# A change to a kernel

A Trainium2 kernel in raw Bass. Each change is traced through the code before it is run; then its result is given, and at the end why.

## The inputs

The reference program's inputs, by name, type and shape:

~~~text
x: float32 [16, 56, 128]
ctx_1024: float32 [16, 1500, 128]
fside_SxS2_0: float32 [56, 1500]
L0_attn_Wq: float32 [128, 128]
L0_attn_Wk: float32 [128, 128]
L0_attn_Wv: float32 [128, 128]
L0_attn_Wo: float32 [128, 128]
L0_xattn_W_q: float32 [128, 1024]
L0_xattn_W_k: float32 [128, 1024]
L0_xattn_W_v: float32 [128, 1024]
L0_xattn_W_out: float32 [1024, 128]
L0_xattn_b_out: float32 [128]
L0_ffn_gate_w: float32 [128, 8]
L0_ffn_w1: float32 [8, 128, 512]
L0_ffn_w2: float32 [8, 512, 128]
L1_attn_wq_c: float32 [128]
L1_attn_wq_b: float32 [128]
L1_attn_wk_c: float32 [128]
L1_attn_wk_b: float32 [128]
L1_attn_wv_c: float32 [128]
L1_attn_wv_b: float32 [128]
L1_attn_wo_c: float32 [128]
L1_attn_wo_b: float32 [128]
L1_xattn_W_q: float32 [128, 128]
L1_xattn_b_q: float32 [128]
L1_xattn_W_k: float32 [128, 128]
L1_xattn_b_k: float32 [128]
L1_xattn_W_v: float32 [128, 128]
L1_xattn_b_v: float32 [128]
L1_xattn_W_o: float32 [128, 128]
L1_xattn_b_o: float32 [128]
L1_ffn_Wg: float32 [128, 8]
L1_ffn_bg: float32 [8]
L1_ffn_Wt: float32 [128, 1]
L1_ffn_bt: float32 [1]
L1_ffn_W1: float32 [8, 128, 512]
L1_ffn_b1: float32 [8, 512]
L1_ffn_W2: float32 [8, 512, 128]
L1_ffn_b2: float32 [8, 128]
~~~

## The kernel

This version passes the check below. Parts that the changes do not touch are left out, as marked.

~~~python
import math
import numpy as np
import concourse.bass as bass
from concourse import mybir
from contextlib import ExitStack
B, S, D = 16, 56, 128
NTOK = B * S
HALF = NTOK // 2
QTOK = NTOK // 4
HB = B // 2
NH = 16
HQ = NH * S
# ... lines 13 to 18 left out
KB = 500
NKB = S2 // KB
E = 8
# ... lines 22 to 29 left out
GA = 4
QUAD = 4 * HD
WCOLS = E + 1
HL_COLS = 12 * S2 + 3 * HQ
KROWS = 3 * QUAD + 2
# ... lines 35 to 39 left out
def decoder_kernel(nc, t, out):
    fp32, fp32r = mybir.dt.float32, mybir.dt.float32r
    ALU, ACT, AX = mybir.AluOpType, mybir.ActivationFunctionType, mybir.AxisListType.X
    ctx = ExitStack()
    with ctx:
# ... lines 45 to 49 left out
        ones = sb("ones", [128, 128])
# ... lines 51 to 70 left out
        X = sb("X", [128, NTOK])
# ... lines 72 to 76 left out
        part_max = sb("part_max", [128, 2, NKB])
# ... lines 78 to 80 left out
        row_inv = sb("row_inv", [128, 2 * GA])
# ... lines 82 to 127 left out
        sm = [carve(128, NH * 64).rearrange("p (a h s) -> p a h s", a=2, h=8) for i in range(2)]
        sm_T = [carve(128, 8 * 128).rearrange("p (g t) -> p g t", g=8) for i in range(2)]
        sm_max = [carve(128, NH).rearrange("p (a h) -> p a h", a=2) for i in range(2)]
# ... lines 131 to 163 left out
        XC, SQ, XN = (prob1[:, i * NTOK:(i + 1) * NTOK] for i in range(3))
# ... lines 165 to 174 left out
        PS = ctx.enter_context(nc.psum_tensor("PS", [128, 8, 512], fp32))
# ... lines 176 to 193 left out
        names = ("q v qkv vcopy kset vset scores sub exp tr trc pv norm out").split()
# ... lines 195 to 197 left out
        names = "q scores mx exp tr trc pv idiag inv invc norm out qh trh kspl vspl qp qpa qpd".split()
# ... lines 199 to 201 left out
        names = ("wqrep qp qhi qlo qset ones kmm khi klo stack vmm vev mxmm mx nmsplit nmtr nmcopy nmrow "
                 "sc exp pv padd sum norm wo out").split()
# ... lines 204 to 208 left out
        class Chain:
            def __init__(self):
                self.count = 0
            def link(self, eng, ins):
                ins.then_inc(dve_step, 1)
                self.count = self.count + 1
                eng.wait_ge(dve_step, self.count)
        def hold_clock(count):
            for i in range(count):
                nc.tensor.matmul(PS[:, 7, 0:HALF], mean_w[:, :], half_of(X, i % 2), start=True, stop=True)
        def norm_tensor(pe, n, between=None):
            if n == 0:
                pe.wait_ge(ld_x, 16)
                pe.wait_ge(consts_set, 1)
            else:
                pe.wait_ge(x_ready, n)
            for h in range(2):
                nc.tensor.matmul(PS[:, h, 0:HALF], mean_w[:, :], half_of(X, h), start=True, stop=True)\
                    .then_inc(ln_mean, 1)
            if between:
                between()
            else:
                hold_clock(2)
            for h in range(2):
                pe.wait_ge(ln_squared, 2 * n + h + 1)
                for j in range(2 * h, 2 * h + 2):
                    mm = nc.tensor.matmul(PS[32 * j:32 * j + 32, 2, 0:QTOK], mean_w[:, 0:32],
                                          SQ[:, j * QTOK:(j + 1) * QTOK], start=True, stop=True)
            mm.then_inc(ln_var, 1)
            hold_clock(3)
            pe.wait_ge(ln_inv, n + 1)
            for j in range(4):
                mm = nc.tensor.matmul(PS[:, j, 0:QTOK], ones[32 * j:32 * j + 1, :],
                                      ln_scale[32 * j:32 * j + 1, :], start=True, stop=True)
            mm.then_inc(ln_spread, 1)
            hold_clock(2)
        def norm_scalar(act, n):
            for h in range(2):
                act.wait_ge(ln_centred, 2 * n + h + 1)
                nc.scalar.activation(half_of(SQ, h), half_of(XC, h), ACT.Square).then_inc(ln_squared, 1)
            act.wait_ge(ln_var, n + 1)
            nc.scalar.activation(ln_scale, PS[:, 2, 0:QTOK], ACT.Sqrt, bias=eps[:, 0:1]).then_inc(ln_std, 1)
            nc.scalar.preload_act_table(ACT.Exp)
        def norm_vector(dve, n):
            for h in range(2):
                dve.wait_ge(ln_mean, 2 * n + h + 1)
                nc.vector.tensor_tensor(half_of(XC, h), half_of(X, h), PS[:, h, 0:HALF], ALU.subtract)\
                    .then_inc(ln_centred, 1)
            dve.wait_ge(ln_std, n + 1)
            nc.vector.reciprocal(ln_scale, ln_scale).then_inc(ln_inv, 1)
            dve.wait_ge(ln_spread, n + 1)
            for h in range(2):
                nc.vector.tensor_tensor(half_of(XN, h).rearrange("p (a t) -> p a t", a=2),
                                        half_of(XC, h).rearrange("p (a t) -> p a t", a=2),
                                        PS[:, 2 * h:2 * h + 2, 0:QTOK], ALU.mult).then_inc(xn_ready, 1)
        def wait_past(eng, signal, b, back):
            if not isinstance(b, int) or b >= back:
                eng.wait_ge(signal, b - (back - 1))
        def self_tensor(pe, l, n):
            m = sa[l]
            if l == 0:
                pe.wait_ge(ld_sa, 16 * SA_LOADS)
            else:
                pe.wait_ge(ld_sa1, 16 * 4)
            for h in range(2):
                pe.wait_ge(xn_ready, 2 * n + h + 1)
                for w in range(2):
                    mm = nc.tensor.matmul(PS[:, 2 * h + w, 0:HALF], sa_w[:, w, :], half_of(XN, h),
                                          start=True, stop=True)
                    if h == 1:
                        mm.then_inc(m["q"], 1)
            if l == 1:
                pe.wait_ge(la["khi"], 3)
                pe.wait_ge(la["klo"], 3)
            for b in range(B):
                for r in (slice(0, 64), slice(64, 128)):
                    mm = nc.tensor.matmul(PS[r, 4 + b // 4, (b % 4) * 128:(b % 4 + 1) * 128],
                                          XN_pad[:, b * S:b * S + 64], sa_w[:, 2, :], start=True, stop=True)
                if b % 4 == 3:
                    mm.then_inc(m["v"], 1)
            def scores(p):
                pe.wait_ge(m["kset"], p + 1)
                if p >= 2:
                    pe.wait_ge(m["sub"], p - 1)
                else:
                    pe.wait_ge(m["qkv"], 2)
                for b in range(2):
                    for a in range(2):
                        r = slice(64 * a, 64 * a + 64)
                        at = (2 * p + b) * S
                        mm = nc.tensor.matmul(PS[64 * b:64 * b + 64, 2 * (p % 2) + a, 0:8 * S], q_all[r, at:at + 64],
                                              k_heads[p % 2][r, b, :, :].rearrange("p h s -> p (h s)"),
                                              start=True, stop=True)
                mm.then_inc(m["scores"], 1)
            def turn(p):
                pe.wait_ge(m["exp"], p + 1)
                for a in range(2):
                    if p:
                        pe.wait_ge(m["trc"], 2 * p - 1 + a)
                    else:
                        pe.wait_ge(m["vcopy"], a + 1)
                    for g in range(4):
                        mm = nc.tensor.transpose(PS[:, 4 + a, g * 128:(g + 1) * 128],
                                                 sm[p % 2][:, a, 2 * g:2 * g + 2, :].rearrange("p h s -> p (h s)"),
                                                 ident[:, :])
                    mm.then_inc(m["tr"], 1)
            def values(p):
                pe.wait_ge(m["vset"], p + 1)
                pe.wait_ge(m["trc"], 2 * p + 2)
                if p >= 2:
                    pe.wait_ge(m["norm"], p - 1)
                else:
                    pe.wait_ge(m["vcopy"], 3 + p)
                for e in range(2):
                    for j in range(4):
                        nc.tensor.matmul(PS[32 * j:32 * j + 32, 6 + p % 2, 128:256], pair_mask[:, e, :],
                                         sm_T[p % 2][:, 2 * j + e, :], start=e == 0, stop=e == 1)
                for b in range(2):
                    for e in range(2):
                        for j in range(4):
                            mm = nc.tensor.matmul(PS[32 * j:32 * j + 32, 6 + p % 2, b * 64:b * 64 + S],
                                                  v_heads[:, p, 4 * b + j, e, :],
                                                  sm_T[p % 2][:, 2 * j + e, b * 64:b * 64 + S],
                                                  start=e == 0, stop=e == 1)
                mm.then_inc(m["pv"], 1)
            scores(0)
            scores(1)
            for p in range(PAIRS):
                turn(p)
                if p + 2 < PAIRS:
                    scores(p + 2)
                if p:
                    values(p - 1)
            values(PAIRS - 1)
            for a in range(2):
                pe.wait_ge(m["norm"], PAIRS // 2 * (a + 1))
                if l == 1:
                    nc.tensor.matmul(PS[:, a, 0:HALF], sa_w[:, 3, :], sa_bv[:, 0:1].broadcast_to([128, HALF]),
                                     start=True, stop=False)
                mm = nc.tensor.matmul(PS[:, a, 0:HALF], sa_w[:, 3, :], half_of(att, a), start=l == 0, stop=True)
                mm.then_inc(m["out"], 1)
        def self_gpsimd(pool, l):
            m = sa[l]
            def keys(p):
                if p >= 2:
                    pool.wait_ge(m["scores"], p - 1)
                k = k_all[:, 2 * p * S:2 * (p + 1) * S].rearrange("p (b a s) -> p b a s", b=2, a=1)
                nc.gpsimd.tensor_tensor(
                    k_heads[p % 2], k.broadcast_to([128, 2, 8, S]),
                    half_mask[:, :].rearrange("p (b h a) -> p b h a", b=1, a=1).broadcast_to([128, 2, 8, S]),
                    ALU.mult).then_inc(m["kset"], 1)
            def values(p):
                pool.wait_ge(m["vcopy"], p // 2 + 1)
                v = v_all[:, 2 * p * D:2 * (p + 1) * D].rearrange("p (t a c) -> p t a c", t=8, a=1)
                nc.gpsimd.tensor_tensor(
                    v_heads[:, p, :, :, :], v.broadcast_to([128, 8, 2, 32]),
                    pair_mask[:, :, :].rearrange("p (t e) c -> p t e c", t=1).broadcast_to([128, 8, 2, 32]),
                    ALU.mult).then_inc(m["vset"], 1)
            pool.wait_ge(consts_set, 2)
            pool.wait_ge(m["qkv"], 2)
            keys(0)
            keys(1)
            for p in range(PAIRS):
                values(p)
                if p + 2 < PAIRS:
                    keys(p + 2)
        def self_scalar(act, l):
            m = sa[l]
            def copy_values(i):
                act.wait_ge(m["v"], i + 1)
                nc.scalar.activation(v_all[:, i * 512:(i + 1) * 512], PS[:, 4 + i, :], ACT.Copy)\
                    .then_inc(m["vcopy"], 1)
            def exps(p):
                act.wait_ge(m["sub"], p + 1)
                at = sm[p % 2][:, :, :, 0:S]
                nc.scalar.activation(at, at, ACT.Exp).then_inc(m["exp"], 1)
            def copy_probs(p, a):
                act.wait_ge(m["tr"], 2 * p + a + 1)
                if p >= 2:
                    act.wait_ge(m["pv"], p - 1)
                nc.scalar.activation(sm_T[p % 2][:, 4 * a:4 * a + 4, :],
                                     PS[:, 4 + a, :].rearrange("p (g t) -> p g t", g=4), ACT.Copy)\
                    .then_inc(m["trc"], 1)
            for i in range(4):
                copy_values(i)
            exps(0)
            for p in range(PAIRS):
                if p + 1 < PAIRS:
                    exps(p + 1)
                copy_probs(p, 0)
                copy_probs(p, 1)
            nc.scalar.preload_act_table(ACT.Sqrt)
        def self_vector(dve, l, chain):
            m = sa[l]
            for p in range(2):
                chain.link(dve, nc.vector.memset(sm[p][:, :, :, :], 0.0))
            if l == 0:
                chain.link(dve, nc.vector.memset(q_all[:, NTOK:NTOK + 8], 0.0))
            q_out = q_all[:, 0:NTOK]
            dve.wait_ge(m["q"], 1)
            if l == 0:
                dve.wait_ge(ld_const, 16 * CONST_LOADS)
                for w, x in ((0, q_out), (1, k_all)):
                    if w == 1:
                        dve.wait_ge(m["q"], 2)
                    table = rope[:, w, :].rearrange("p (a s) -> p a s", a=1).broadcast_to([128, HB, S])
                    for h in range(2):
                        ins = nc.vector.tensor_tensor(
                            x[:, h * HALF:(h + 1) * HALF].rearrange("p (b s) -> p b s", b=HB),
                            PS[:, 2 * h + w, 0:HALF].rearrange("p (b s) -> p b s", b=HB), table, ALU.mult)
                    ins.then_inc(m["qkv"], 1)
            else:
                nc.vector.tensor_scalar(halves(q_out), PS[:, 0:3:2, 0:HALF], sa_bias[:, 0:1], HD ** -0.5,
                                        ALU.add, ALU.mult).then_inc(m["qkv"], 1)
                dve.wait_ge(m["q"], 2)
                nc.vector.tensor_scalar(halves(k_all[:, :]), PS[:, 1:4:2, 0:HALF], sa_bias[:, 1:2], None, ALU.add)\
                    .then_inc(m["qkv"], 1)
            def centre(p):
                dve.wait_ge(m["scores"], p + 1)
                sc = PS[:, 2 * (p % 2):2 * (p % 2) + 2, 0:8 * S].rearrange("p a (h s) -> p a h s", h=8)
                chain.link(dve, nc.vector.tensor_reduce(sm_max[p % 2], sc, AX, ALU.max))
                if p >= 2:
                    dve.wait_ge(m["tr"], 2 * (p - 1))
                most = sm_max[p % 2].rearrange("p a (h s) -> p a h s", s=1).broadcast_to([128, 2, 8, S])
                nc.vector.tensor_tensor(sm[p % 2][:, :, :, 0:S], sc, most, ALU.subtract).then_inc(m["sub"], 1)
            def normalise(p):
                dve.wait_ge(m["pv"], p + 1)
                ps = PS[:, 6 + p % 2, :]
                chain.link(dve, nc.vector.reciprocal(
                    sm_inv[p % 2], ps[:, 128:256].rearrange("p (b s) -> p b s", b=2)[:, :, 0:S]))
                dst = att[:, 2 * p * S:2 * (p + 1) * S].rearrange("p (b s) -> p b s", b=2)
                ps = ps[:, 0:128].rearrange("p (b s) -> p b s", b=2)[:, :, 0:S]
                nc.vector.tensor_tensor(dst, ps, sm_inv[p % 2], ALU.mult).then_inc(m["norm"], 1)
            centre(0)
            for p in range(PAIRS):
                if p + 1 < PAIRS:
                    centre(p + 1)
                if p:
                    normalise(p - 1)
            normalise(PAIRS - 1)
            dve.wait_ge(m["out"], 2)
            if l == 0:
                nc.vector.tensor_tensor(halves(X[:, :]), halves(X[:, :]), two(0), ALU.add).then_inc(x_ready, 1)
            else:
                nc.vector.scalar_tensor_tensor(halves(X[:, :]), two(0), sa_bias[:, 3:4], halves(X[:, :]),
                                               ALU.add, ALU.add).then_inc(x_ready, 1)
        def fold_tensor(pe):
            pe.wait_ge(ld_fold, 16 * 4)
            for k in range(8):
                odd, w = k // 2 % 2, 2 * (k // 4)
                r = slice(XD * odd, XD * odd + XD)
                wait_past(pe, fold_ev, k, 4)
                for j in range(4):
                    pair = 4 * (k % 2) + j
                    mm = nc.tensor.matmul(PS[:, 4 + k % 4, j * 128:(j + 1) * 128], fold_in[w][r, pair, :],
                                          fold_in[w + 1][r, pair, :], start=True, stop=True)
                mm.then_inc(fold_mm, 1)
        def fold_scalar(act):
            for k in range(8):
                act.wait_ge(fold_mm, k + 1)
                if k < 4:
                    dst = qk_fold.rearrange("p (g a) c -> p a g c", a=2)[:, k // 2 % 2, 4 * (k % 2):4 * (k % 2) + 4, :]
                else:
                    dst = vo_first[k % 2].rearrange("p (g a) c -> p a g c", a=2)[:, k // 2 % 2, :, :]
                nc.scalar.activation(dst,
                                     PS[:, 4 + k % 4, :].rearrange("p (h c) -> p h c", h=4), ACT.Copy,
                                     scale=XD ** -0.5 if k < 4 else 1.0).then_inc(fold_ev, 1)
        def keep_fold(sp):
            sp.wait_ge(fold_ev, 8)
            for i in range(2):
                sp.dma_start(vo_kept[:, i * 1024:(i + 1) * 1024], free[i]).then_inc(vo_out, 16)
            sp.wait_ge(vo_out, 32)
        def take_fold(sp):
            sp.wait_ge(xa[0]["tr"], 2 * NC * (B - 1) + NC)
            sp.dma_start(prob0[:, 0:NH * 128], vo_kept).then_inc(vo_out, 16)
        def bias_vector(dve, chain):
            f, s = prob0[:, 0:S2], prob0[:, S2:S2 + HQ]
            dve.wait_ge(ld_bias, 48)
            nc.vector.tensor_copy(bias_sel, s)
            chain.link(dve, nc.vector.tensor_copy(bias_rows, f))
            nc.vector.tensor_tensor(bias_rows[64:128, :], f[64:128, :], bias_rows[64:128, :].bitcast(fp32),
                                    ALU.subtract).then_inc(bias_split, 1)
        def by_scalar(g, k):
            return k % 3 == 0 or g == 0 and k % 3 == 2
        def slot_chunks(l, s):
            if s < GA:
                return 1, range(3 * s, 3 * s + 3)
            n = NC // GROUPS[l][1]
            return 0, range(n * (s - GA), n * (s - GA) + n)
        def copied(m, b, g, k):
            mine = [(h, c) for h in range(2) for c in range(NC) if by_scalar(h, c) == by_scalar(g, k)]
            return m["tra" if by_scalar(g, k) else "trc"], len(mine) * b + mine.index((g, k)) + 1
        def cross_tensor(pe, l, n):
            m = xa[l]
            tiles = sum(GROUPS[l])
            def project(b, par, piece):
                if piece == 0:
                    pe.wait_ge(ld_k[1], (b + 1) * 16)
                    wait_past(pe, m["invc"], 2 * b, 4)
                    if not isinstance(b, int) or b:
                        pe.wait_ge(m["vev"], 3 * b)
                if piece == 3:
                    wait_past(pe, m["invc"], 2 * b, 3)
                if piece < 3:
                    if piece:
                        pe.wait_ge(m["kev"], 3 * b + piece)
                    nc.tensor.matmul(PS[:, 7, 0:KB], xa_w[:, 1, :], ctxT[:, piece * KB:(piece + 1) * KB],
                                     start=True, stop=True).then_inc(m["kmm"], 1)
# ... lines 517 to 527 left out
            def scores(b, par, s, j):
# ... lines 529 to 535 left out
                cols = slice(j * KB, (j + 1) * KB)
                dst = PS[0:TROWS[l], j, 0:KB]
                wait_past(pe, m["exp"], NKB * (tiles * b + s) + j, NKB)
# ... lines 539 to 547 left out
            def transposes(b, g, k):
                at = 2 * NC * b + NC * g + k
                size, n = GROUPS[l][g], TROWS[l]
                if k == 0:
                    pe.wait_ge(m["exp"], NKB * (tiles * b + (GA if g == 0 else tiles)))
# ... lines 553 to 563 left out
                mm.then_inc(m["tr"], 1)
# ... lines 565 to 589 left out
            def sums(b, g):
# ... lines 591 to 595 left out
                if l == 0:
                    mm = nc.tensor.matmul(PS[:, 7, 0:128 * size], ones[:, :],
                                          inv_diag[g][:, 0:size, :].rearrange("p a b -> p (a b)"),
                                          start=True, stop=True)
                else:
                    n, cols = TROWS[l], inv_diag[g][:, :, :].rearrange("p a b -> p (a b)")
                    for j in range(4):
                        mm = nc.tensor.matmul(PS[32 * j:32 * j + 32, 7, 0:n], ones[0:n, 0:32],
# ... lines 604 to 702 left out
        def cross_gpsimd(pool, l):
# ... lines 704 to 706 left out
            def once(x):
                o = ones[0:x.shape[0], 0:1]
                if len(x.shape) == 3:
                    o = o.rearrange("p (a b) -> p a b", a=1)
                return o.broadcast_to(list(x.shape))
            def link(ins):
                ins.then_inc(pool_step, 1)
                pool_count[0] = pool_count[0] + 1
                steps[0] += 1
                pool.wait_ge(pool_step, pool_count[0])
            def halve(hi, lo, x, last):
                link(nc.gpsimd.tensor_tensor(hi, x, once(x), ALU.mult))
                nc.gpsimd.tensor_tensor(lo, x, hi.bitcast(fp32), ALU.subtract).then_inc(last, 1)
            def queries(b, par):
# ... lines 721 to 723 left out
                else:
                    q = q_quad[:, :, bass.ds(b * S, S)].rearrange("p j (a q) -> p j a q", a=1)
                    link(nc.gpsimd.tensor_tensor(
                        q_diag1.rearrange("p (j r q) -> p j r q", j=4, r=4), q.broadcast_to([3 * QUAD, 4, 4, S]),
                        quad_mask[0:3 * QUAD, :].rearrange("p (j r a) -> p j r a", j=1, a=1)
                        .broadcast_to([3 * QUAD, 4, 4, S]), ALU.mult))
                    by_tile = q_diag1.rearrange("p (j g c) -> p g j c", j=4, g=2)
                    dst = q_quad_diag[par].rearrange("p (g j c) -> p g j c", g=2, j=4)
                    for g in range(2):
                        ins = nc.gpsimd.tensor_tensor(dst[:, g, :, :], by_tile[:, g, :, :],
                                                      once(by_tile[:, g, :, :]), ALU.mult)
                    link(ins)
                    for g in range(2):
                        low = slice(QUAD, 2 * QUAD)
                        ins = nc.gpsimd.tensor_tensor(dst[low, g, :, :], by_tile[low, g, :, :],
                                                      dst[low, g, :, :].bitcast(fp32), ALU.subtract)
                    ins.then_inc(m["q"], 1)
# ... lines 741 to 798 left out
        def cross_scalar(act, l):
            m = xa[l]
            tiles = sum(GROUPS[l])
            if l == 0:
                for h in range(0, NH, 2):
                    act.wait_ge(m["qp"], h + 1)
                    for a in range(2):
                        ins = nc.scalar.activation(
                            QO[:, a * HB:(a + 1) * HB, h * S:(h + 1) * S],
                            PS[:, a, 0:HALF].rearrange("p (b s) -> p b s", b=HB), ACT.Copy)
                    ins.then_inc(m["qpa"], 1)
            def copy_chunk(b, g, k):
# ... lines 811 to 814 left out
                act.wait_ge(m["tr"], at + 1)
# ... lines 816 to 822 left out
            def exps(b, s, j):
                g = 0 if s < GA else 1
                if j == 0:
                    act.wait_ge(m["mx"], tiles * b + s + 1)
                    if s == 0:
                        wait_past(act, m["tr"], 2 * NC * b, 1 + NC)
                    if s == GA:
                        wait_past(act, m["tr"], 2 * NC * b, 1)
# ... lines 831 to 833 left out
                nc.scalar.activation(tile_prob(l, g, s - GA * g)[:, j * KB:(j + 1) * KB], PS[r, j, 0:KB], ACT.Exp,
                                     bias=neg_max[r, s:s + 1],
                                     accum_out=part_sum[r, s, j:j + 1]).then_inc(m["exp"], 1)
            def copy_inv(b, g):
                n = 128 * GROUPS[l][g] if l == 0 else TROWS[l]
                act.wait_ge(m["inv"], 2 * b + g + 1)
                wait_past(act, m["norm"], 2 * b + g, 1)
                nc.scalar.activation(inv_cols[:, 0:n], PS[:, 7, 0:n], ACT.Copy).then_inc(m["invc"], 1)
            def chunk(b, g, k, first):
                if l == 1 and k == 0 and not first:
                    copy_inv(*((b, 0) if g else (b - 1, 1)))
                copy_chunk(b, g, k)
                if l == 0 and k == 1 and not first:
                    copy_inv(*((b, 0) if g else (b - 1, 1)))
            def batch(b, par):
                first = isinstance(b, int) and b == 0
                last = isinstance(b, int) and b == B - 1
                for s in range(tiles):
                    g, ks = slot_chunks(l, s)
                    if g == 0:
                        todo = [(b, 0, k, first) for k in ks]
                    else:
                        todo = [] if first else [(b - 1, 1, k, False) for k in ks]
                    early = 3 if l == 1 and ks[0] > 0 else 1
                    for c in todo[:early]:
                        chunk(*c)
                    exps(b, s, 0)
                    for c in todo[early:2]:
                        chunk(*c)
                    exps(b, s, 1)
                    for c in todo[max(early, 2):3]:
                        chunk(*c)
                    exps(b, s, 2)
                    if l == 1 and not last and s < 3:
                        keys(b + 1, s)
                    for c in todo[max(early, 3):]:
                        chunk(*c)
            if l == 1:
                for piece in range(3):
                    keys(0, piece)
            batch(0, 0)
            batch(1, 1)
            batch(2, 0)
            with act.Fori(3, B - 2, 2) as i:
                batch(i, 1)
                batch(i + 1, 0)
            batch(B - 1, 1)
            for k in range(NC):
                chunk(B - 1, 1, k, False)
            copy_inv(B - 1, 1)
            nc.scalar.preload_act_table(ACT.Sqrt)
        def cross_vector(dve, l, chain):
            m = xa[l]
            tiles = sum(GROUPS[l])
            if l == 0:
                for h in range(1, NH, 2):
                    dve.wait_ge(m["qp"], h + 1)
                    for a in range(2):
                        ins = nc.vector.tensor_copy(
                            QO[:, a * HB:(a + 1) * HB, h * S:(h + 1) * S],
                            PS[:, 2 + a, 0:HALF].rearrange("p (b s) -> p b s", b=HB))
                    ins.then_inc(m["qpd"], 1)
            else:
                nc.vector.tensor_copy(wq_quad, xa_w[:, 0, :].rearrange("p (j a c) -> p j a c", j=4, a=1)
                                      .broadcast_to([128, 4, 3, QUAD])).then_inc(m["vo"], 1)
                for j in range(4):
                    dve.wait_ge(m["qp"], j + 1)
                    nc.vector.tensor_scalar(halves(q_quad[:, j, :]), PS[0:3 * QUAD, 2 * j:2 * j + 2, 0:HALF],
                                            xa_bq[:, j:j + 1], HD ** -0.5, ALU.add, ALU.mult)\
                        .then_inc(m["qpd"], 1)
            def values(b, par, piece):
                dve.wait_ge(m["vmm"], 3 * b + piece + 1)
                if piece == 0:
                    wait_past(dve, m["pv"], 2 * NC * b, 2 * NC + 1)
                nc.vector.tensor_tensor(
                    vals[par][0:KC, 4 * piece:4 * piece + 4, :],
                    PS[0:KC, 7, :].rearrange("p (c d) -> p c d", c=4),
                    xa_bv[0:KC, :].rearrange("p (a d) -> p a d", a=1).broadcast_to([KC, 4, D]),
                    ALU.add).then_inc(m["vev"], 1)
            def maxima(b, s):
                r = slice(0, TROWS[l])
                for j in range(NKB):
                    dve.wait_ge(m["scores"], NKB * (tiles * b + s) + j + 1)
                    ins = nc.vector.tensor_reduce(part_max[r, s % 2, j:j + 1], PS[r, j, 0:KB], AX, ALU.max)
                    if j < NKB - 1:
                        ins.then_inc(dve_step, 1)
                        chain.count = chain.count + 1
                chain.link(dve, ins)
                wait_past(dve, m["exp"], NKB * (tiles * b + s) + NKB - 1, NKB * tiles)
                nc.vector.tensor_reduce(neg_max[r, s:s + 1], part_max[r, s % 2, :], AX, ALU.max, negate=True)\
                    .then_inc(m["mx"], 1)
            def copy_chunk(b, g, k):
                at = 2 * NC * b + NC * g + k
                n = TROWS[l] * GROUPS[l][g]
                if l == 0:
                    dve.wait_ge(m["trh"], at + 1)
                    wait_past(dve, m["pv"], at, 3)
                    nc.vector.tensor_tensor(pL[k % 3][0:KC, 0:n], PS[0:KC, 3 + k % 2, 0:n],
                                            pH[k % 3][0:KC, 0:n].bitcast(fp32), ALU.subtract)\
                        .then_inc(m["trc"], 1)
                elif not by_scalar(g, k):
                    dve.wait_ge(m["tr"], at + 1)
                    wait_past(dve, m["pv"], at, 3)
                    nc.vector.tensor_copy(pT[k % 3][0:KC, 0:n], PS[0:KC, 3 + k % 2, 0:n]).then_inc(m["trc"], 1)
            def reciprocals(b, g):
                n, size = TROWS[l], GROUPS[l][g]
                c, r = slice(GA * g, GA * g + size), slice(0, n)
                dve.wait_ge(m["exp"], NKB * (tiles * b + GA * g + size))
                chain.link(dve, nc.vector.tensor_reduce(row_sum[r, c], part_sum[r, c, :], AX, ALU.add))
                chain.link(dve, nc.vector.reciprocal(row_inv[r, c], row_sum[r, c]))
                wait_past(dve, m["inv"], 2 * b + g, 2)
                nc.vector.tensor_tensor(
                    inv_diag[g][:, :, :].rearrange("p a c -> p (a c)")[r, 0:size * n]
                    .rearrange("p (a c) -> p a c", a=size),
                    ident[r, r].rearrange("p (a c) -> p a c", a=1).broadcast_to([n, size, n]),
                    row_inv[r, c].rearrange("p (j a) -> p j a", a=1).broadcast_to([n, size, n]),
                    ALU.mult).then_inc(m["idiag"], 1)
            def scale_out(b, g):
                dve.wait_ge(m["invc"], 2 * b + g + 1)
                dve.wait_ge(m["pv"], 2 * NC * b + NC * g + NC)
                n = 128 * GROUPS[l][g] if l == 0 else TROWS[l]
                dst = QO_flat[:, bass.ds(b * HQ + g * GA * 128, n)] if l == 0 else \
                    out_q[:, bass.ds(b * 4 * S + g * n, n)]
                nc.vector.tensor_tensor(dst, PS[:, 5 + g, 0:n], inv_cols[:, 0:n], ALU.mult).then_inc(m["norm"], 1)
            def chunk(b, g, k, first):
                copy_chunk(b, g, k)
                if k == 2 and not first:
                    scale_out(*((b, 0) if g else (b - 1, 1)))
                if k == (9 if l == 0 else NC - 1):
                    reciprocals(b, g)
            def queries(b, par, part):
                dve.wait_ge(m["qh"], b + 1)
                n = HQ // 2
                c = slice(part * n, part * n + n)
                nc.vector.tensor_tensor(qL[par][:, c], QO_flat[:, bass.ds(b * HQ + part * n, n)],
                                        qH[par][:, c].bitcast(fp32), ALU.subtract).then_inc(m["q"], 1)
            def batch(b, par):
                first = isinstance(b, int) and b == 0
                last = isinstance(b, int) and b == B - 1
                for s in range(tiles):
                    maxima(b, s)
                    g, ks = slot_chunks(l, s)
                    for k in ks:
                        if g == 0:
                            chunk(b, 0, k, first)
                        elif not first:
                            chunk(b - 1, 1, k, False)
                    if l == 0 and s in (1, 2) and not last:
                        queries(b + 1, 1 - par, s - 1)
                    if l == 1 and not last and 3 < s < 7:
                        values(b + 1, 1 - par, s - 4)
            if l == 1:
                for piece in range(3):
                    values(0, 0, piece)
            else:
                queries(0, 0, 0)
                queries(0, 0, 1)
            batch(0, 0)
            batch(1, 1)
            batch(2, 0)
            per_batch = 3 * tiles + 4
            start = chain.count
            with dve.Fori(3, B - 2, 2) as i:
                chain.count = (i - 3) * per_batch + start
                batch(i, 1)
                batch(i + 1, 0)
            chain.count = start + per_batch * (B - 4)
# ... lines 1001 to 1006 left out
            nc.vector.scalar_tensor_tensor(halves(X[:, :]), two(0), bias, halves(X[:, :]), ALU.add, ALU.add)\
# ... lines 1008 to 1012 left out
        def late_tensor(pe):
            m = la
            def keys(b, piece, bank):
                if piece == 0:
                    pe.wait_ge(ld_late[b % 2], 16 * (b // 2 + 1))
                nc.tensor.matmul(PS[:, bank, 0:KB], xa_w[:, 1, :], late_ctx[b % 2][:, piece * KB:(piece + 1) * KB],
# ... lines 1019 to 1039 left out
            def maxima(b, u):
# ... lines 1041 to 1046 left out
                at = (s // 2) * S2 + w * KB
                nc.tensor.matmul(PS[0:2 * S, w, 0:KB], late_q[b % 3][0:3 * QUAD, s * 2 * S:(s + 1) * 2 * S],
                                 late_k[b % 3][0:3 * QUAD, at:at + KB], start=True, stop=True)\
# ... lines 1050 to 1055 left out
            def scores(b, c, half):
# ... lines 1057 to 1059 left out
                if at >= 2:
                    pe.wait_ge(m["exp"], at - 1)
# ... lines 1062 to 1067 left out
                mm.then_inc(m["sc"], 1)
            def product(b, c):
# ... lines 1070 to 1074 left out
                pe.wait_ge(m["exp"], 2 * n + 2)
# ... lines 1076 to 1081 left out
            def sums(b):
                pe.wait_ge(m["padd"], (NC - 1) * (b + 1))
                for j in range(4):
                    mm = nc.tensor.matmul(PS[32 * j:32 * j + 32, 5 + b % 2, 4 * S:8 * S], ones[0:KC, 0:32],
                                          late_acc[b % 2][:, j * 4 * S:(j + 1) * 4 * S], start=True, stop=True)
                mm.then_inc(m["sum"], 1)
            def out_half(a):
                pe.wait_ge(m["norm"], HB * (a + 1))
                nc.tensor.matmul(PS[:, a, 0:HALF], xa_w[:, 3, :], xa_bv[:, 0:1].broadcast_to([128, HALF]),
# ... lines 1091 to 1143 left out
        def late_gpsimd(pool):
            m = la
            def add(b, c):
                n = NC * b + c
                pool.wait_ge(m["exp"], 2 * n + 2)
# ... lines 1149 to 1155 left out
                nc.gpsimd.tensor_tensor(late_acc[b % 2], before, late_p[n % LATE_P], ALU.add).then_inc(m["padd"], 1)
            pool.wait_ge(sa[1]["vset"], PAIRS)
            for i in range(3):
                ins = nc.gpsimd.memset(late_k[i][3 * QUAD:KROWS, :].bitcast(fp32), 1.0)
            ins.then_inc(m["ones"], 1)
            pool.wait_ge(m["ones"], 1)
            pool.wait_ge(ld_xa, 16 * XA_LOADS)
            pool.wait_ge(x_ready, 4)
            nc.gpsimd.tensor_tensor(
                late_wo,
                xa_w[:, 3, :].rearrange("p (a o) -> p a o", a=1).broadcast_to([128, 4, 128]),
                quad_mask[:, :].rearrange("p (h a) -> p h a", a=1).broadcast_to([128, 4, 128]),
                ALU.mult).then_inc(m["wo"], 1)
            pool.wait_ge(m["wo"], 1)
            for b in range(B):
                for c in range(1, NC):
                    add(b, c)
        def late_sync(sp):
# ... lines 1174 to 1179 left out
            def stack(b):
                sp.wait_ge(m["khi"], 3 * (b + 1))
                sp.wait_ge(m["klo"], 3 * (b + 1))
                if b >= 3:
                    sp.wait_ge(m["sc"], 2 * NC * (b - 2))
# ... lines 1185 to 1195 left out
        def late_scalar(act):
            m = la
            def keys(b, piece, bank):
# ... lines 1199 to 1201 left out
                nc.scalar.activation(late_kH[:, piece * KB:(piece + 1) * KB], PS[:, bank, 0:KB], ACT.Identity,
# ... lines 1203 to 1210 left out
            def queries(b):
                if b >= 3:
                    act.wait_ge(m["sc"], 2 * NC * (b - 2))
                else:
                    act.wait_ge(m["qlo"], 4)
                for r in range(4):
                    ins = nc.scalar.activation(
                        late_q[b % 3][0:3 * QUAD, 0:HQ].rearrange("p (j r q) -> p j r q", j=4, r=4)[:, :, r, :],
                        late_qHL.bitcast(fp32)[:, :, b * S:(b + 1) * S], ACT.Copy, scale=quad_mask[0:3 * QUAD, r:r + 1])
                ins.then_inc(m["qset"], 1)
            def exps(b, c, half):
                at = 2 * (NC * b + c) + half
                act.wait_ge(m["sc"], at + 1)
# ... lines 1224 to 1228 left out
                nc.scalar.activation(
                    late_p[n % LATE_P][:, half * 8 * S:(half + 1) * 8 * S].rearrange("p (a q) -> p a q", a=2),
                    late_scores(half), ACT.Exp, scale=HD ** -0.5).then_inc(m["exp"], 1)
            def place_maxima(b):
# ... lines 1233 to 1237 left out
                act.wait_ge(m["ones"], 1)
                if b >= 3:
                    act.wait_ge(m["sc"], 2 * NC * (b - 2))
# ... lines 1241 to 1272 left out
        def late_vector(dve, chain):
            m = la
            def keys(b, piece, bank):
# ... lines 1276 to 1278 left out
                c = slice(piece * KB, (piece + 1) * KB)
                nc.vector.scalar_tensor_tensor(late_kL[:, c], PS[:, bank, 0:KB], xa_bias[:, 1:2],
                                               late_kH[:, c].bitcast(fp32), ALU.add, ALU.subtract)\
                    .then_inc(m["klo"], 1)
            def maxima(b, u):
                dve.wait_ge(m["mxmm"], NKB * 8 * b + u + 1)
                nc.vector.tensor_reduce(late_part[b % 2][:, u // NKB, u % NKB:u % NKB + 1],
                                        PS[0:2 * S, u % NKB, 0:KB], AX, ALU.max).then_inc(m["mx"], 1)
            def split_maxima(b):
# ... lines 1288 to 1291 left out
                nc.vector.tensor_reduce(late_nm[b % 2], late_part[b % 2], AX, ALU.max, negate=True)
                chain.link(dve, nc.vector.tensor_reduce(hl[:, 0:8], late_part[b % 2], AX, ALU.max, negate=True))
                nc.vector.tensor_tensor(hl[:, 8:16], late_nm[b % 2], hl[:, 0:8].bitcast(fp32), ALU.subtract)\
# ... lines 1295 to 1304 left out
            def rest():
                nc.vector.tensor_copy(late_wq, xa_w[:, 0, :].rearrange("p (j a c) -> p j a c", j=4, a=1)
                                      .broadcast_to([128, 4, 3, QUAD])).then_inc(m["wqrep"], 1)
                for j in range(4):
# ... lines 1309 to 1311 left out
                    nc.vector.scalar_tensor_tensor(at, PS[low, 2 * (j % 2):2 * (j % 2) + 2, 0:HALF],
                                                   xa_bq[low, j:j + 1], at.bitcast(fp32), ALU.add, ALU.subtract)\
# ... lines 1314 to 1328 left out
                nc.vector.scalar_tensor_tensor(halves(X[:, :]), two(0), xa_bias[:, 3:4], halves(X[:, :]),
                                               ALU.add, ALU.add).then_inc(x_ready, 1)
# ... lines 1331 to 1403 left out
        def experts_gpsimd(pool, l):
            m = ff[l]
            pool.wait_ge(x_ready, 2 if l == 0 else 5)
            def halve(hl, x, signal):
                nc.gpsimd.tensor_tensor(hl[0], x, ones[:, 0:1].broadcast_to([128, FF]), ALU.mult)\
# ... lines 1409 to 1411 left out
                nc.gpsimd.tensor_tensor(hl[1], x, hl[0].bitcast(fp32), ALU.subtract).then_inc(signal, 1)
# ... lines 1413 to 1447 left out
        def experts_scalar(act, l):
# ... lines 1449 to 1451 left out
            ins = nc.scalar.activation(gate[:, :, 0:E], gate[:, :, 0:E], ACT.Exp)
            if l == 1:
                ins = nc.scalar.activation(gate[:, :, E:WCOLS], gate[:, :, E:WCOLS], ACT.Exp, scale=-1.0)
            ins.then_inc(m["gexp"], 1)
# ... lines 1456 to 1493 left out
        def experts_vector(dve, l, chain):
# ... lines 1495 to 1497 left out
            def per_batch(x):
                return x.rearrange("p (b a) -> p b a", a=1).broadcast_to([S, B, E])
            dve.wait_ge(xn_ready, 6 if l == 0 else 12)
            chain.link(dve, nc.vector.tensor_copy(xn_hl[0], XN[:, :]))
            nc.vector.tensor_tensor(xn_hl[1], XN[:, :], xn_hl[0].bitcast(fp32), ALU.subtract).then_inc(m["xsp"], 1)
# ... lines 1503 to 1507 left out
            else:
                chain.link(dve, nc.vector.tensor_tensor(
                    gate[:, :, :], logits,
                    gate_b[:, :].rearrange("p (a e) -> p a e", a=1).broadcast_to([S, B, WCOLS]), ALU.add))
            chain.link(dve, nc.vector.tensor_reduce(st[0], G, AX, ALU.max))
            nc.vector.tensor_tensor(G, G, per_batch(st[0]), ALU.subtract).then_inc(m["gsub"], 1)
            dve.wait_ge(m["gexp"], 1)
            chain.link(dve, nc.vector.tensor_reduce(st[1], G, AX, ALU.add))
# ... lines 1516 to 1518 left out
            else:
                chain.link(dve, nc.vector.tensor_tensor(gate2[:, :, :], G, per_batch(st[2]), ALU.mult))
                z = gate[:, :, E]
                chain.link(dve, nc.vector.tensor_scalar(st[0], z, 1.0, None, ALU.add))
                chain.link(dve, nc.vector.reciprocal(st[1], st[0]))
                chain.link(dve, nc.vector.tensor_scalar(st[0], st[1], THRESHOLD, None, ALU.mult))
                chain.link(dve, nc.vector.tensor_tensor(gate2[:, :, :], gate2[:, :, :], per_batch(st[0]),
                                                        ALU.subtract))
                chain.link(dve, nc.vector.tensor_scalar(gate2[:, :, :], gate2[:, :, :], 0.0, None, ALU.max))
                chain.link(dve, nc.vector.tensor_reduce(st[1], gate2[:, :, :], AX, ALU.add))
                chain.link(dve, nc.vector.tensor_scalar(st[2], st[1], 0.0, None, ALU.is_equal))
                chain.link(dve, nc.vector.tensor_tensor(st[3], st[1], st[2], ALU.add))
# ... lines 1531 to 1549 left out
            ins = nc.vector.tensor_tensor(
                w_blk[:, :, :], w_be[:, :].rearrange("p (a s) -> p a s", a=1).broadcast_to([128, B, S]),
                batch_mask[:, :].rearrange("p (b a) -> p b a", a=1).broadcast_to([128, B, S]), ALU.mult)
            ins.then_inc(m["blk"], 1)
# ... lines 1554 to 1556 left out
            nc.vector.tensor_tensor(w_blk_hl[1], flat, w_blk_hl[0].bitcast(fp32), ALU.subtract)\
                .then_inc(m["bsp"], 1)
            def select(e, par):
                wait_past(dve, m["wmm"], e, 2)
                nc.vector.tensor_copy(mask_cols[par], expert_mask[:, bass.ds(e, 1)].broadcast_to([128, 128]))\
                    .then_inc(m["wsel"], 1)
            def low(e, f):
                dve.wait_ge(m["hhi"], NF * e + f + 1)
                at = slice(f * NTOK, (f + 1) * NTOK)
                nc.vector.tensor_tensor(hid_hl[1][:, at], hidden[:, f, :], hid_hl[0][:, at].bitcast(fp32),
                                        ALU.subtract).then_inc(m["hlo"], 1)
            if l == 1:
                dve.wait_ge(m["b2mm"], 1)
                nc.vector.tensor_tensor(halves(X[:, :]), halves(X[:, :]), two(4), ALU.add).then_inc(m["ymul"], 1)
            select(0, 0)
            start = chain.count
            def step(e, par, final=False):
# ... lines 1574 to 1580 left out
                ins = nc.vector.tensor_tensor(halves(XC[:, :]), two(4), halves(w_cols[:, par, :]), ALU.mult)
                ins.then_inc(m["ymul"], 1)
# ... lines 1583 to 1585 left out
                ins = nc.vector.tensor_tensor(X[:, :], X[:, :], XC[:, :], ALU.add)
                if final:
                    ins.then_inc(x_ready, 1)
                else:
                    chain.link(dve, ins)
# ... lines 1591 to 1601 left out
        def _(sp):
# ... lines 1603 to 1619 left out
            sp.dma_start(gate_b[:, 0:E], t["L1_ffn_bg"].broadcast_to([S, E])).then_inc(ld_ffn, 16)
            sp.dma_start(gate_b[:, E:WCOLS], t["L1_ffn_bt"].broadcast_to([S, 1])).then_inc(ld_ffn, 16)
# ... lines 1622 to 1697 left out
        def _(dve):
            chain = Chain()
            nc.vector.memset(b1[:, 0, :], 0.0)
            nc.vector.memset(ones[:, :], 1.0)
# ... lines 1702 to 1705 left out
            for e in range(2):
                for hh in range(2):
                    at = 16 * e + 8 * hh
                    ins = nc.vector.memset(pair_mask[64 * hh:64 * hh + 64, e, at:at + 8], 1.0)
            chain.link(dve, ins)
            dve.wait_ge(ld_const, 16 * CONST_LOADS)
            chain.link(dve, nc.vector.tensor_tensor(half_mask[:, :], head_mask[:, 0:8], head_mask[:, 8:16], ALU.add))
# ... lines 1713 to 1732 left out
def kernel(**inputs):
# ... lines 1734 to 1764 left out
    freqs = np.exp(np.arange(0, HD, 2, dtype=np.float32) * np.float32(-math.log(10000.0) / HD))
# ... lines 1766 to 1784 left out
~~~

## The check

Each version is built for the chip and then run in the instruction-level simulator with its race detector on. The run must end, and the outputs must be finite and agree with the reference within bounds. A version can fail by a data race, a semaphore race, a deadlock, NaN or inf, wrong values, a read of memory that it has not written, or a refusal by the build. The simulator fills memory that was never written with NaN and refuses most reads of bytes that still belong to an earlier tile. The race detector takes semaphore waits and drains, with what follows from them, as order. Queue order serves between TensorE's matmuls and transposes, except in the row-tile case below; on another engine it does not order a compute instruction's write after an earlier compute instruction's read, whatever the distance. It also counts as data races, when nothing orders them, two engines on one PSUM bank and 32-partition quadrant, reads included; two matmuls from different row tiles of one tiling mode into one bank and quadrant; and two Pool instructions in which different Q7 cores both read or both write the same 16 partitions, the cores being counted from each operand's start partition. A wait on an engine's compute instruction covers its earlier compute instructions. Most reads of SBUF or PSUM bytes last written under another tensor's name are refused, padding included.

## Change 1, to the kernel above

~~~diff
--- before.py
+++ after.py
@@ -914,7 +914,7 @@
                 r = slice(0, TROWS[l])
                 for j in range(NKB):
                     dve.wait_ge(m["scores"], NKB * (tiles * b + s) + j + 1)
-                    ins = nc.vector.tensor_reduce(part_max[r, s % 2, j:j + 1], PS[r, j, 0:KB], AX, ALU.max)
+                    ins = nc.vector.tensor_tensor_reduce(PS[r, j, 0:KB], PS[r, j, 0:KB], ones[:, 0:1].broadcast_to([128, KB]), row_inv[:, 0:1], -3e38, ALU.add, ALU.max, part_max[r, s % 2, j:j + 1])
                     if j < NKB - 1:
                         ins.then_inc(dve_step, 1)
                         chain.count = chain.count + 1
~~~

### Trace

1. The diff has one hunk, in `maxima(b, s)` of `cross_vector`. The `tensor_reduce` of `PS[r, j, 0:KB]` with `ALU.max` becomes `tensor_tensor_reduce`. In argument order its operands are `PS[r, j, 0:KB]` (destination, then first input), `ones[:, 0:1]` broadcast to [128, 500], `row_inv[:, 0:1]`, -3e38, add, max, and `part_max[r, s % 2, j:j + 1]`. It touches PSUM banks 0 to 2, `ones`, `row_inv` and `part_max`. The increments and waits are unchanged.

2. Are the shapes consistent? KB is 500 and fits a 512-column bank. For l = 0, `sums` uses 128 columns per tile, and `reciprocals` lays out `ident[r, r]` in blocks of n = `TROWS[l]`. So n is 128 there and the 128-row `ones` matches `r`. The l = 1 branch implies 112 rows, since `out_q` advances `4 * S` = 224 per batch in two groups. The constant and the call sites are left out; `take_fold` names `xa[0]`, so l = 0 is the instance followed here.

3. Is the operand placement legal? One tensor input is PSUM and the other SBUF. The Trainium skill's PSUM page allows at most one PSUM tensor input to a VectorE instruction and does not count pointer scalars. The destination is fp32 in PSUM, which VectorE may write. `ones` and `row_inv` both start at partition 0, so no quadrant mismatch arises. Whether this builder method accepts a [P, 1] operand in fourth place is not printed.

4. Does the added PSUM write race? DVE waits `m["scores"]` >= `NKB * (tiles * b + s) + j + 1`; for b = 0, s = 0 these are 1, 2 and 3, for banks 0, 1 and 2. ACT begins its exponentials only after `act.wait_ge(m["mx"], tiles * b + s + 1)`. That `mx` increment belongs to the second reduction, which follows `chain.link(dve, ins)`. The wait on the last of three instructions covers the earlier ones. PE refills a bank behind `wait_past(pe, m["exp"], NKB * (tiles * b + s) + j, NKB)`, so the write lies between the matmul and the exponential.

5. Is `part_max` still counted correctly? For j = 0 and 1 the code does `ins.then_inc(dve_step, 1)` and raises `chain.count`; j = 2 goes through `chain.link`. Three increments per slot remain, so `per_batch = 3 * tiles + 4` = 25 holds for seven tiles: 21 from maxima and two links from each of two `reciprocals`. The semaphore values stay the same on the first, middle and last trips.

6. Who writes `ones` first? The DVE body begins with `nc.vector.memset(ones[:, :], 1.0)`, and linked instructions follow it before any cross attention. That operand is initialised.

7. Who writes `row_inv` first? It is its own tensor, `sb("row_inv", [128, 2 * GA])`. The only printed writer is `nc.vector.reciprocal(row_inv[r, c], row_sum[r, c])` in `reciprocals`. For l = 0 that is called from `chunk` at `k == 9`.

8. When is that on the first batch? `batch(0, 0)` calls `maxima(0, 0)` before any chunk. For s = 0 to 3, `slot_chunks` returns group 1, and `elif not first` skips those chunks. At s = 4 the n = 12 // 3 = 4 chunks are 0 to 3; at s = 5, 4 to 7; at s = 6, 8 to 11, which include 9. Thus `reciprocals(0, 0)` runs only after `maxima(0, 6)`: 21 of the new instructions precede the first write. The first reads column 0, all 128 partitions, while it is unwritten.

9. Could the values be harmless anyway? With NaN in `row_inv` as a multiplier, bank 0 becomes NaN, then the exponentials. Even with real numbers, the destination overwrites the scores with a shifted and rescaled version (add of 1, factor 1/row-sum), and ACT reads those altered scores. Values would be wrong too.

10. Ranking: the unwritten `row_inv` read is certain on every schedule and comes at the first changed instruction. NaN in the outputs and altered scores are its later effects. A build refusal over the method's operand form is possible but not shown by the lines. The forecast is a failure by reading never-written memory.

Verdict before the run: it reads memory that it has not written, or goes out of bounds (chance of passing: 3 in 100).

### Result

The version read memory that it had not written, or went out of bounds.

~~~text
RuntimeError: Attempt to read data for sbuf tensor row_inv (id: 38) accessed memory that's uninitialized
~~~

## Trying a fix

Step 8 found this fault: `row_inv` in the message is the fourth operand, `row_inv[:, 0:1]`, read by `maxima(0, 0)` before `reciprocals(0, 0)` writes it. The id 38 only labels that tensor. The repair needs an initialised neutral factor and, by step 9, unchanged scores: `ones` with `ALU.mult`.

~~~diff
--- before.py
+++ after.py
@@ -915,5 +915,5 @@
                 for j in range(NKB):
                     dve.wait_ge(m["scores"], NKB * (tiles * b + s) + j + 1)
-                    ins = nc.vector.tensor_tensor_reduce(PS[r, j, 0:KB], PS[r, j, 0:KB], ones[:, 0:1].broadcast_to([128, KB]), row_inv[:, 0:1], -3e38, ALU.add, ALU.max, part_max[r, s % 2, j:j + 1])
+                    ins = nc.vector.tensor_tensor_reduce(PS[r, j, 0:KB], PS[r, j, 0:KB], ones[r, 0:1].broadcast_to([TROWS[l], KB]), ones[r, 0:1], -3e38, ALU.mult, ALU.max, part_max[r, s % 2, j:j + 1])
                     if j < NKB - 1:
                         ins.then_inc(dve_step, 1)
~~~

`ones` is filled by the first DVE instructions, so no operand is unwritten. Two factors of 1.0 leave each score as it was, and the maximum from -3e38 equals the old one. Counts do not move, and the bank write stays between the `scores` wait and `mx`. The remaining risk is the method's operand meaning: if the fourth operand is not a factor, or the accumulator takes another value, the results would be wrong. A pass is likely. Chance of passing: 82 in 100.

The patched version passed the check.

The passing run confirms that the read of unwritten memory is gone and that the in-place PSUM write raised no race; the patched version was not run on a chip. The patch cures the fault and keeps `tensor_tensor_reduce`. It gives up the `row_inv` operand and `ALU.add`. Neither `ALU.mult` nor the slices `ones[r, 0:1]` were tested alone, so their need is not proven. The pass does not establish the method's full operand meaning.

## Why change 1 failed

The deciding rule is the check's: most reads of never-written memory fail, and this VectorE instruction's read of `row_inv` is one of them. Before the change these lines were safe because `tensor_reduce` took only `PS[r, j, 0:KB]`, which the `m["scores"]` wait guards, so `maxima` had no operand that a later `reciprocals` fills.

On a chip (not run) the instruction would take in whatever bytes SBUF held, and later softmax reciprocals of other rows, neither belonging to a row maximum. The Trainium skill's VectorE page describes a scalar operand as a value read per partition. Harm is likely, although the role of this operand in the method is not printed.

The trace in hindsight. The right cause was reached, and steps 7 and 8 decided it. The numbers in steps 4 and 5 also hold: waits of 1, 2 and 3, and `per_batch` 25. Step 6 is inexact: the DVE body begins with `nc.vector.memset(b1[:, 0, :], 0.0)`, and the memset of `ones` is its second instruction, which is still early enough.

Steps 1, 3 and 9 assume the method's operand order, and step 9's "factor 1/row-sum" assumes the scalar's role; neither is printed. The NaN spreading in steps 9 and 10 was not run, since the read was refused. The first result settles step 3's doubt: the build accepted the form. The patched version keeps the PSUM destination and passes the race detector, which bears out step 4. Step 9's altered scores stay untested on their own, since the patch replaced the add and the `row_inv` operand together.

To carry over. When a replacement instruction borrows an existing buffer as an operand, find that buffer's first write and count the uses before it on the first trip, where skipped branches such as `elif not first` can push the write late.
